# A change to a kernel

A Trainium2 kernel in raw Bass. Each change is traced through the code before it is run; then its result is given, and at the end why.

## The inputs

The reference program's inputs, by name, type and shape:

~~~text
x: float32 [12500, 64]
src: int32 [400000]
dst: int32 [400000]
edge_attr_32: float32 [400000, 32]
L0_gnn_W1: float32 [96, 64]
L0_gnn_b1: float32 [64]
L0_gnn_g1: float32 [64]
L0_gnn_be1: float32 [64]
L0_gnn_W2: float32 [64, 64]
L0_gnn_b2: float32 [64]
L0_gnn_Wu: float32 [128, 64]
L0_gnn_bu: float32 [64]
L0_gnn_gn: float32 [64]
L0_gnn_bn: float32 [64]
L1_gnn_W1: float32 [64, 256]
L1_gnn_b1: float32 [256]
L1_gnn_W2: float32 [256, 64]
L1_gnn_b2: float32 [64]
~~~

## The kernel

This version passes the check below. Parts that the changes do not touch are left out, as marked.

~~~python
import concourse.bass as bass
from concourse import mybir
from contextlib import ExitStack
def build_gnn(nc, x, src, dst, src_rows, dst_rows, dst_heads, head_cols, edge_quads, W1, b1, g1, be1, W2, b2, Wu, bu, gn, bn, M1, c1, M2, c2, out):
    f32, bf16, i32, i16 = mybir.dt.float32, mybir.dt.bfloat16, mybir.dt.int32, mybir.dt.int16
    ALU = mybir.AluOpType
    ACT = mybir.ActivationFunctionType
    X = mybir.AxisListType.X
    EPS = 1e-5
    N, F = x.shape
    ED = W1.shape[0] - F
    BLOCKS, BC = src.shape[1], src.shape[2]
# ... lines 13 to 15 left out
    WIN = 40
    WINDOWS = -(-N // WIN)
    H = M1.shape[1]
    HS = H // 128
    TP = max(t for t in range(1, 129) if N % t == 0)
    T = N // TP
    Q = 4
    CH = 20 if T % 20 == 0 else Q
    CHUNKS = T // CH
    BQ = CH // Q
# ... lines 26 to 30 left out
    NT = -(-N // 128)
    TILES = NT
    DUOS = -(-TILES // 2)
# ... lines 34 to 37 left out
    PARTS = T // UC
    SHARE = 20
    TE = 2 * SHARE
    TL = T - TE
# ... lines 42 to 44 left out
    KC = COLS // 125
    KP = COLS // CHUNKS
    GP = 8
    GPS = 64 // GP
    GW = 128
    assert EB == 8 * 128 and COLS == 125 * KC and (HEAD * KC) % HQ == 0 and COLS % CHUNKS == 0 and TILES == 2 * DUOS
    assert T % UC == 0 and UC % 2 == 0 and FIRST_FREE[-1] < BLOCKS
    assert CHUNKS == BQ and NT <= 98 and 4 * T <= 512 and (BLOCKS - 1) * BC < COLS <= BLOCKS * BC
    assert BC % 4 == 0 and T % CH == 0 and CH % Q == 0 and F == 64 and ED == 32 and TP * Q <= 512
    ctx = ExitStack()
    with ctx:
        def sb(name, shape, dt=f32):
            return ctx.enter_context(nc.sbuf_tensor(name, shape, dt))
        def region(name, size):
            left = [sb(name, [128, size // 4]), 0]
            def view(shape, dt=f32):
                count = 1
                for n in shape[1:]:
                    count *= n
                words = (count * (2 if dt == bf16 else 4) + 3) // 4
                part = left[0][0:shape[0], left[1]:left[1] + words]
                left[1] += words
                assert left[1] <= size // 4, (name, left[1] * 4, size)
                if dt != f32:
                    part = part.bitcast(dt)[:, 0:count]
                if len(shape) > 2:
                    names = "abcd"[:len(shape) - 1]
                    part = part.rearrange(f"p ({' '.join(names)}) -> p {' '.join(names)}",
                                          **{k: n for k, n in zip(names[:-1], shape[1:-1])})
                return part
# ... lines 75 to 77 left out
        def sem(name):
            return ctx.enter_context(nc.semaphore(name))
# ... lines 80 to 82 left out
        xtab = nc.dram_tensor("residual_rows", (N, F), f32, kind="Internal").ap()
        ktab = nc.dram_tensor("source_keys", (E + SLOTS,), f32, kind="Internal").ap()
        etab = nc.dram_tensor("stored_counts_early", (TILES, 2, 128, GW * SHARE), bf16, kind="Internal").ap()
        ltab = nc.dram_tensor("stored_counts_late", (TILES, 128, GW * TL), bf16, kind="Internal").ap()
        cT = sb("cT", [128, N + GW])
# ... lines 88 to 97 left out
        ioh = sb("ioh", [128, 2 * T], bf16)
# ... lines 99 to 109 left out
        m1 = sb("m1", [2 * F, H])
        twin = sb("twin", [128, F])
        c2col = sb("c2col", [128, 1])
        m2 = sb("m2", [128, HS, F])
        gcol = sb("gcol", [128, 2])
        b2col = sb("b2col", [128, 1])
        c1col = sb("c1col", [128, HS])
# ... lines 117 to 119 left out
        ident = sb("ident", [128, 128])
# ... lines 121 to 124 left out
        stat = sb("stat", [TP, 4, CH])
# ... lines 126 to 130 left out
        XB = T * F * 4
        UPD = XB + 5 * CH * F * 4 + 2 * Q * TP * 4
        SETUP = UPD + Q * F * 4
        room = max(SETUP + 4 * (COLS + 1) + 2 * COLS + 2 + 3 * 4 * KP + 1024, XB + 3 * HS * Q * TP * 4,
                   UPD + Q * F * 4 + GW * T * 2, XB + 64384)
        view, again = region("node_buffers", room)
        xs = view([TP, T, F])
        xc = view([TP, CH, F])
        sqc = view([TP, CH, F])
        prow = view([TP, CH, F])
        cols = view([128, 2, Q * TP])
        hpad = view([TP, CH, 2 * F])
        b1q = view([1, Q, F])
# ... lines 144 to 147 left out
        ioh_i = view([128, 2 * T], i32)
        again(XB)
        zn = view([128, UN, BC, F])
        sq = view([128, UN, BC, F])
        msgT = view([128, 2, PAIRS * 128])
        hT = view([128, 2, PAIRS * 128])
        msg = view([128, 2, BC, F])
        STAGES = 3
        stage = view([128, STAGES, 2 * GP * T], bf16)
        PAIR_SLOTS = 4
        low_hot = view([128, PAIR_SLOTS, GP, 128], bf16)
        high_hot = view([128, PAIR_SLOTS, GP, 2 * T], bf16)
        early_counts = [None, view([128, GW * SHARE], bf16)]
        again(XB)
        HB = 3
        hid = view([128, HB, HS, Q * TP])
        feat = view([128, 2, Q * TP])
        again()
# ... lines 166 to 171 stand in the diff
        xu = view([TP, UC, F])
        upd = view([TP, UC, F])
        xuc = view([TP, UC, F])
        xsq = view([TP, UC, F])
        hrow = view([TP, UC, F])
        rest = view([TP, UC, F])
        staged_parts = view([TP, UC, 3, F], bf16)
        buq = view([1, UC // 2, F])
        early_counts[0] = view([128, GW * SHARE], bf16)
        again(XB)
        again(SETUP)
        dst_n1 = view([128, COLS + 1], i32)
        relc = view([128, COLS], bf16)
        part_i = view([128, KP], i32)
# ... lines 186 to 190 left out
        eq23 = [view([128, COLS], bf16) for _ in range(2)]
# ... lines 192 to 194 left out
        view, again = region("edge_buffers", max(3 * F * T * 2, 2 * 4 * BLOCKS * BC + 12 * 1024))
# ... lines 196 to 218 left out
        ps = ctx.enter_context(nc.psum_tensor("ps", [128, 8, 512], f32))
        zp, tp, mp, ag = ([ps[:, 2 * k + i, :] for i in range(2)] for k in range(4))
        x_t = x.rearrange("(t p) f -> p t f", p=TP)
        out_t = out.rearrange("(t p) f -> p t f", p=TP)
        ptab_t = ptab.rearrange("(t p) f -> p t f", p=TP)
        xtab_t = xtab.rearrange("(t p) f -> p t f", p=TP)
# ... lines 225 to 230 left out
        def wait(eng, semaphore, value):
            if not isinstance(value, int) or value > 0:
                eng.wait_ge(semaphore, value)
# ... lines 234 to 245 left out
        def rstd_step(v, k, total, y, t, result=None):
            if k == 0:
                return v.tensor_scalar(total, total, 1.0 / F, EPS, ALU.mult, ALU.add)
            if k == 1:
                return v.tensor_scalar(t.bitcast(i32), total.bitcast(i32), 1, None, ALU.logical_shift_right)
            if k == 2:
                return v.tensor_scalar(y.bitcast(i32), t.bitcast(i32), -1.0, float(0x5F3759DF), ALU.mult, ALU.add)
# ... lines 253 to 256 left out
            return v.scalar_tensor_tensor(y if result is None or k + 1 < RSTD else result, t, 1.5, y, ALU.add, ALU.mult)
# ... lines 258 to 264 left out
        s_x = [sem(f"x_loaded{g}") for g in range(CHUNKS)]
# ... lines 266 to 304 left out
        with nc.Block() as block:
            @block.sync
            def _(sp):
                def load_x(g):
                    sp.dma_start(xs[:, g * CH:(g + 1) * CH, :], x_t[:, g * CH:(g + 1) * CH, :]).then_inc(s_x[g], 16)
# ... lines 310 to 318 left out
                for k in range(2):
                    sp.dma_start(m1[k * F:(k + 1) * F, :], M1).then_inc(s_w, 16)
                sp.dma_start(c2col[0:F, :], c2.unsqueeze(1)).then_inc(s_w, 16)
                sp.dma_start(m2[:, :, :], M2.rearrange("(h p) f -> p h f", p=128)).then_inc(s_w, 16)
                for h in range(HS):
                    sp.dma_start(c1col[:, h:h + 1], c1[h * 128:(h + 1) * 128].unsqueeze(1)).then_inc(s_w, 16)
# ... lines 325 to 334 left out
                for g in range(2, CHUNKS):
# ... lines 336 to 342 left out
                for g in range(CHUNKS):
                    for q in range(BQ):
                        wait(sp, s_prc, BQ * g + q + 1)
                        sp.dma_start(ptab_t[:, g * CH + q * Q:g * CH + (q + 1) * Q, :],
                                     prow[:, q * Q:(q + 1) * Q, :]).then_inc(s_ps[q], 16)
# ... lines 348 to 354 left out
                for q in range(BQ):
                    sp.wait_ge(s_ps[q], 16 * CHUNKS)
                sp.wait_ge(s_pst, 16 * CHUNKS)
                sp.wait_ge(s_pz, 16)
            @block.gpsimd
            def _(pool):
# ... lines 361 to 399 left out
            def _(v):
                v.memset(w2d[:, :], 0.0).then_inc(s_const, 1)
                v.memset(c2col[:, :], 0.0).then_inc(s_const, 1)
# ... lines 403 to 405 left out
                v.memset(cT[:, N:N + GW], 0.0).then_inc(s_const, 1)
# ... lines 407 to 409 left out
                v.tensor_scalar(ident[:, :], iot[:, :], 0.0, None, ALU.is_equal).then_inc(s_const, 1)
# ... lines 411 to 416 left out
                def chunk(g):
                    v.wait_ge(s_x[g], 16)
                    xg = xs[:, g * CH:(g + 1) * CH, :]
                    v.tensor_reduce(stat[:, 0, :], xg, X, ALU.add).then_inc(s_norm, 1)
# ... lines 421 to 426 left out
                    v.tensor_reduce(stat[:, 2, :], sqc[:, :, :], X, ALU.add).then_inc(s_norm, 1)
# ... lines 428 to 431 left out
                def weights():
                    v.wait_ge(s_w, WL)
                    for k, (lo, w) in enumerate(((F, w1n[F:2 * F, :]), (0, b1r[:, :]))
                                              + tuple((i * ED, w1e[i * ED:(i + 1) * ED, i * F:(i + 1) * F]) for i in range(4))):
                        m = wmean[lo:lo + w.shape[0], k:k + 1]
                        v.tensor_reduce(m, w, X, ALU.add).then_inc(s_dstep, 1)
# ... lines 438 to 442 left out
                    v.tensor_copy(b1q[:, :, :], per_tile(b1r[:, :], Q)).then_inc(s_b1, 1)
# ... lines 444 to 469 left out
                def column_keys():
# ... lines 471 to 473 left out
                    for w in range(HEAD):
                        v.tensor_scalar(node[:, w, :], head_k[:, :], float(w), None, ALU.add).then_inc(s_hk, 1)
                    v.wait_ge(s_hk, 1 + HEAD)
                    v.tensor_scalar(node_hi[:, :, :], node[:, :, :], 1.0 / 128, -63.5 / 128, ALU.mult, ALU.add).then_inc(s_hk, 1)
                    v.wait_ge(s_hk, 2 + HEAD)
                    v.tensor_scalar(node_hi[:, :, :], node_hi[:, :, :], float(3 << 22), float(3 << 22),
                                    ALU.add, ALU.subtract).then_inc(s_hk, 1)
                    v.wait_ge(s_hk, 3 + HEAD)
                    v.scalar_tensor_tensor(key_lo[:, :].rearrange("p (w k) -> p w k", w=HEAD), node_hi[:, :, :], -128.0,
                                           node[:, :, :], ALU.mult, ALU.add).then_inc(s_hk, 1)
# ... lines 484 to 527 left out
                for k, least in ((1, HEAD), (3, WIN), (4, SLOTS // 2 + 1)):
                    v.tensor_scalar(worst[:, k:k + 1], worst[:, k:k + 1], 1.0 - least, None, ALU.add).then_inc(s_test, 1)
# ... lines 530 to 540 left out
            def _(a):
                def square(g):
                    wait(a, s_cen, 2 * g + 1)
                    a.activation(sqc[:, :, :], xc[:, :, :], ACT.Square).then_inc(s_sqd, 1)
                def relu(g):
                    wait(a, s_cen, 2 * g + 2)
                    wait(a, s_tr, BQ * g)
                    a.activation(hpad[:, :, F:2 * F], xc[:, :, :], ACT.Relu).then_inc(s_pad, 1)
                def columns(g, q):
                    wait(a, s_tr, BQ * g + q + 1)
                    wait(a, s_cT, BQ * g + max(q - 1, 0))
                    wait(a, s_pr, BQ * g + max(q - 1, 0))
                    a.activation(cols[:, q % 2, :], tp[q % 2][:, 0:Q * TP], ACT.Copy).then_inc(s_cp, 1)
                def table_rows(g, q):
                    wait(a, s_pr, BQ * g + q + 1)
                    wait(a, s_ps[q], 16 * g)
                    a.activation(prow[:, q * Q:(q + 1) * Q, :],
                                 mp[q % 2][0:TP, 0:Q * F].rearrange("p (t f) -> p t f", t=Q),
                                 ACT.Copy).then_inc(s_prc, 1)
                def step(g):
                    last = g - 1
                    for q in range(BQ):
                        if q == min(2, BQ - 1) and g < CHUNKS:
                            square(g)
                        if g > 0:
                            columns(last, q)
                            if q:
                                table_rows(last, q - 1)
                    if g > 0:
                        table_rows(last, BQ - 1)
                    if g < CHUNKS:
                        relu(g)
                a.wait_ge(s_const, 15)
                for g in range(CHUNKS + 1):
                    step(g)
            @block.tensor
            def _(pe):
# ... lines 578 to 580 left out
                def turn(g, q):
                    wait(pe, s_cp, BQ * g + max(q - 1, 0))
                    for t in range(Q):
                        mm = pe.transpose(tp[q % 2][:, t * TP:(t + 1) * TP], hpad[:, q * Q + t, :],
                                          ident[0:TP, 0:TP])
                    mm.then_inc(s_tr, 1)
                def column_counts(w):
                    pe.wait_ge(s_eq, w + 1)
                    for k in range(KC):
                        mm = pe.matmul(zp[1][0:125, w * KC + k:w * KC + k + 1], eqs[w % 4][:, k * 125:(k + 1) * 125],
                                       one_col[:, :], start=True, stop=True)
                    mm.then_inc(s_cnt, 1)
                def column_products(i):
                    last = HEAD * KC // HQ - 1
                    pe.wait_ge(s_hoh, 3 * i + 3)
                    for q in range(HQ):
                        mm = pe.matmul(zp[0][:, 0:NT], hol[:, i % 2, q // 2, :, q % 2], hoh[:, i % 2, q // 2, :, q % 2],
                                       start=(i == 0 and q == 0), stop=(i == last and q == HQ - 1))
                    mm.then_inc(s_hist, 1)
# ... lines 600 to 604 left out
                def chunk(g):
                    wait(pe, s_pad, g + 1)
                    turn(g, 0)
                    for q in range(BQ):
# ... lines 609 to 614 left out
                        for t in range(Q):
                            mm = pe.matmul(mp[q % 2][0:TP, t * F:(t + 1) * F], cols[F:2 * F, q % 2, t * TP:(t + 1) * TP],
                                           w1n[F:2 * F, :], start=False, stop=(t == Q - 1))
                        mm.then_inc(s_pr, 1)
# ... lines 619 to 633 left out
                pe.transpose(ag[0][0:1, 0:128], worst[:, 6:7], ident[:, :]).then_inc(s_wt, 1)
        def gather_column(pool, table, half, j, c, done):
            pool.indirect_dma_start(
                out=gat[:, j, c, :], out_offset=None, in_=table[:, :],
                in_offset=bass.IndirectOffsetOnAxis(ap=idx[:, half, j, c:c + 1], axis=0)).then_inc(done, 16)
# ... lines 639 to 641 left out
        def edge_products(pe, j, o=None):
            o = zp[0] if o is None else o
            for k in range(QUADS):
                mm = pe.matmul(o[:, k * 4 * F:(k + 1) * 4 * F], ea[:, j, k, :], w1e[:, :], start=True, stop=True)
            return mm
        def transposes(pe, j, o=None):
            o = tp[0] if o is None else o
            for k in range(PAIRS):
                mm = pe.transpose(o[:, k * 128:(k + 1) * 128],
# ... lines 651 to 654 left out
        def back_transposes(pe, half):
            for k in range(PAIRS):
                mm = pe.transpose(mp[1][:, k * 128:(k + 1) * 128], msgT[:, half, k * 128:(k + 1) * 128], ident[:, :])
# ... lines 658 to 662 left out
        def window_sums(pe, j, rows_of, to):
            for k in range(PAIRS):
                mm = pe.matmul(to[:, 0:2 * WIN], rows_of[:, 2 * k:2 * k + 2, :].rearrange("p c f -> p (c f)"),
# ... lines 666 to 705 left out
        def flagged(eng):
            return eng.value_load(flag[0:1, 0:1], min_val=0, max_val=1)
# ... lines 708 to 828 left out
        def update_tensor(pe, k, i):
            if i in (0, 2):
                half = i // 2
# ... lines 832 to 837 left out
                for t in range(HALF_U):
                    at = (k * UC + half * HALF_U + t) * TP
                    mm = pe.matmul(upd_bank[0:TP, t * F:(t + 1) * F], cT[:, at:at + TP], wu[:, :],
                                   start=False, stop=(t == HALF_U - 1))
                mm.then_inc(u_u, 1)
            elif i in (22, 24):
                half = (i - 22) // 2
# ... lines 845 to 847 left out
                for m, q in enumerate(PAIRS_U[half]):
                    two = hrow[:, 2 * q:2 * q + 2, :].rearrange("p o f -> p (o f)")
                    mm = pe.transpose(upd_bank[:, m * TP:(m + 1) * TP], two, ident[0:TP, 0:TP])
                mm.then_inc(u_t, 1)
        def update_scalar(a, k, i):
            if i in (0, 2):
                half = i // 2
# ... lines 855 to 873 left out
            elif i in (22, 24):
                half = (i - 22) // 2
# ... lines 876 to 882 left out
        def update_vector(v, k, i):
# ... lines 884 to 906 left out
            elif i == 13:
                wait(v, u_ld, 16 * k + 16)
                wait(v, u_x, 3 * k + 2)
                v.tensor_tensor(xu[:, :, :], xu[:, :, :], xuc[:, :, :], ALU.add).then_inc(u_x, 1)
            elif at == 4:
# ... lines 912 to 915 left out
                v.tensor_reduce(stat[:, 0, 0:UC], of[:, :, :], X, ALU.add).then_inc(u_v, 1)
# ... lines 917 to 922 left out
            elif at == 7:
                wait(v, u_q, 2 * k + (i > 14) + 1)
                v.tensor_reduce(stat[:, 2, 0:UC], xsq[:, :, :], X, ALU.add).then_inc(u_v, 1)
# ... lines 926 to 934 left out
        with nc.Block() as block:
            @block.sync
            def _(sp):
                def step(e, j):
                    s, n = lagged(e, j, 0)
                    if there(n):
                        wait(sp, g_ep, n - UN + 1)
                        load_edges(sp, n, s, g_ea[s])
                    for u in units_at(e, j, STORE):
                        d, at = u // GPS, u % GPS * 2 * GP
                        wait(sp, c_copy, 4 * u + 4)
                        sp.dma_start(etab[d, :, :, at * SHARE:(at + 2 * GP) * SHARE].rearrange("s p k -> p s k"),
                                     stage[:, u % STAGES, 0:2 * GP * TE].rearrange("p (s k) -> p s k", s=2)).then_inc(c_st[u % STAGES], 16)
                        sp.dma_start(ltab[d, :, at * TL:(at + 2 * GP) * TL],
                                     stage[:, u % STAGES, 2 * GP * TE:2 * GP * T]).then_inc(c_st[u % STAGES], 16)
                    i = visit_at(e, j - 1)
                    if i is not None:
                        for k in range(STAGES):
                            wait(sp, c_st[k], 32 * sum(u % STAGES == k for u in range((i // 2 + 1) * GPS)))
                        wait(sp, v_use, i - 1)
                        sp.dma_start(early_counts[i % 2], etab[i // 2, i % 2, :, :]).then_inc(v_load[i % 2], 16)
                    k, i = update_at(e, j - 6)
                    if i < UPDATE_PIECES:
                        update_sync(sp, k, i)
                with sp.If(flagged(sp) == 0):
                    rounds(step, STORE + 3)
                    for k in range(STAGES):
                        sp.wait_ge(c_st[k], 32 * sum(u % STAGES == k for u in range(UNITS)))
            @block.gpsimd
            def _(pool):
                def step(e, j):
                    s, n = lagged(e, j, 0)
                    b = tile_at(e, j, FETCH)
                    if b is not None and b % 2 == 0:
                        d = b // 2
                        wait(pool, c_pair, 1)
                        wait(pool, c_kt, 2 * (d - 1))
                        wait_alone(pool, "gpsimd")
                        pool.indirect_dma_start(
                            out=node_keys[:, d % 2, :, :].rearrange("p k e -> p (k e)").bitcast(f32), out_offset=None,
                            in_=ktab.unsqueeze(1),
                            in_offset=bass.IndirectOffsetOnAxis(ap=pair_off[:, d:d + 1], axis=0)).then_inc(c_gat[d % 2], 16)
                    if there(n):
                        if s == 0:
                            wait(pool, g_idx[j // UN], 16 * (e + 1))
                        wait(pool, g_z, n - AHEAD + 1)
                        wait_alone(pool, "gpsimd")
                        gather(pool, ptab, j // UN, s, g_gat[s])
                with pool.If(flagged(pool) == 0):
                    rounds(step, 0)
            @block.tensor
            def _(pe):
# ... lines 987 to 992 left out
                def pairs(u, part):
# ... lines 994 to 997 left out
                    for i in range(4):
                        k = part * 4 + i
                        mm = pe.matmul(tp[i // 2][:, i % 2 * 2 * T:(i % 2 + 1) * 2 * T], low_hot[:, u % PAIR_SLOTS, k, :],
                                       high_hot[:, u % PAIR_SLOTS, k, :], start=True, stop=True)
                    mm.then_inc(c_use, 1)
                def select_pairs():
                    for k, (of, parity) in enumerate(((off, 0), (deg, 0), (deg, 1))):
                        for h in range(2):
                            mm = pe.matmul(tp[0][h * 64:(h + 1) * 64, k * DUOS:(k + 1) * DUOS], ident[:, parity:128:2],
                                           of[:, h:h + 2 * DUOS - 1:2], start=True, stop=True)
                    mm.then_inc(c_sel, 1)
                def visit(i):
# ... lines 1010 to 1015 left out
                    for t in range(SHARE):
                        mm = pe.matmul(early_bank, early_counts[i % 2][0:TP, t:t + (GW - 1) * SHARE + 1:SHARE],
                                       hparts_early[:, i % 2 * SHARE + t, :, :].rearrange("p k f -> p (k f)"),
                                       start=(t == 0), stop=(t == SHARE - 1))
                    mm.then_inc(v_use, 1)
                def turn_visit(i):
                    wait(pe, v_sum, 2 * i + 2)
                    wait(pe, v_add, i)
                    pe.transpose(early_turned, early_sums[:, i % 2, :], ident[:, :]).then_inc(v_turn, 1)
                def turn_keys(b):
# ... lines 1026 to 1028 left out
                    half = slice(b % 2 * 64, b % 2 * 64 + 64)
                    for k in range(2):
                        mm = pe.matmul(tp[k][:, 4 * T:4 * T + 64], node_keys[:, b // 2 % 2, :, k], identb[:, half], start=True, stop=True)
                    mm.then_inc(c_kt, 1)
# ... lines 1033 to 1090 left out
            def _(a):
                def squares(e, j):
                    half, q = whole_round(e, j, 1)
                    if in_rounds(q):
                        wait(a, g_z, min(q * UN + UN, BLOCKS) if isinstance(q, int) else q * UN + UN)
                        wait(a, g_red, q)
                        a.activation(sq[:, :, :, :].rearrange("p j c f -> p (j c f)"),
                                     zb[:, half, :, :, :].rearrange("p j c f -> p (j c f)"), ACT.Square).then_inc(g_sq, 1)
                        if in_rounds(q + 2):
                            indices_of_round(a, q + 2, half).then_inc(g_idx[half], 16)
                def staged(u, part):
# ... lines 1102 to 1107 left out
                    a.activation(to[:, part], of[:, :, :, 2 * TE:2 * T], ACT.Copy).then_inc(c_copy, 1)
                def copy_keys(b):
                    wait(a, c_kt, b + 1)
                    wait(a, c_hot, (b - 1) * GPS)
                    a.activation(low_key[:, b % 2, :], tp[0][:, 4 * T:4 * T + 64], ACT.Copy).then_inc(c_kc, 1)
                    a.activation(high_key[:, b % 2, :], tp[1][:, 4 * T:4 * T + 64], ACT.Copy).then_inc(c_kc, 1)
                def step(e, j):
# ... lines 1115 to 1117 left out
                    if there(n):
                        wait(a, g_t, n + 1)
                        wait(a, g_m, n + 1 - 2)
                        a.activation(hT[:, s % 2, :], zp[1][:, 0:PAIRS * 128], ACT.Silu,
                                     bias=gcol[:, 1:2], scale=gcol[:, 0:1]).then_inc(g_h, 1)
# ... lines 1123 to 1151 left out
            def _(v):
                def squares_summed(e, j):
                    _, q = whole_round(e, j, 1)
                    if in_rounds(q):
                        wait(v, g_sq, q + 1)
                        wait(v, g_n, q * UN)
                        v.tensor_reduce(st[:, 0, :], sq[:, :, :, :].rearrange("p j c f -> p (j c) f"), X,
                                        ALU.add).then_inc(g_red, 1)
                def chain(e, j, k):
                    _, q = whole_round(e, j, 1)
# ... lines 1162 to 1164 left out
                def z_ready(e, j):
                    s, n = lagged(e, j, 0)
                    if there(n):
# ... lines 1168 to 1170 left out
                        v.tensor_tensor(zb[:, j // UN % 2, s, :, :],
                                        zp[0][:, 0:BC * F].rearrange("p (c f) -> p c f", c=BC),
                                        gat[:, s, :, :], ALU.add).then_inc(g_z, 1)
                def sums_added(e, j):
                    s, n = lagged(e, j, WADD)
                    if there(n):
# ... lines 1177 to 1181 left out
                        if i is not None:
# ... lines 1183 to 1187 left out
                            v.tensor_tensor(sums, sums, early_bank[:, F:2 * F], ALU.add).then_inc(v_one, 1)
                        if turned is not None:
# ... lines 1190 to 1193 left out
                            nodes = cT[0:F, d * GW:(d + 1) * GW]
                            v.tensor_tensor(nodes, nodes, early_turned, ALU.add).then_inc(v_add, 1)
                        if i is not None:
                            wait(v, v_one, 2 * i + 2)
                            v.tensor_tensor(sums, sums, early_bank[:, 2 * F:3 * F], ALU.add).then_inc(v_sum, 2)
# ... lines 1199 to 1214 left out
                def mask(d):
# ... lines 1216 to 1222 left out
                    v.tensor_tensor(high, high, slot_second[:, :], ALU.add).then_inc(c_test, 1)
# ... lines 1224 to 1269 left out
                with v.If(flagged(v) == 0):
# ... lines 1271 to 1274 left out
                    v.tensor_tensor(pair_deg[:, 1, :], pair_deg[:, 0, :], pair_deg[:, 1, :], ALU.add).then_inc(c_msk, 1)
# ... lines 1276 to 1279 left out
        def general(layer, table):
# ... lines 1281 to 1286 left out
            def gsem(name):
                return as_in_first_layer[name] if layer == 0 else sem(f"general{layer}_{name}")
# ... lines 1289 to 1306 left out
            def scalar(a):
                with a.Fori(0, BLOCKS) as n:
                    a.wait_ge(x_done, n + 1)
                    indices(a, n, 0, 0).then_inc(x_idx, 16)
                    if layer == 0:
# ... lines 1312 to 1314 left out
                        a.activation(hT[:, 0, :], tp[0][:, 0:PAIRS * 128], ACT.Silu,
                                     bias=gcol[:, 1:2], scale=gcol[:, 0:1]).then_inc(x_h, 1)
# ... lines 1317 to 1341 left out
            def vector(v):
# ... lines 1343 to 1345 left out
                with v.Fori(0, BLOCKS) as n:
                    v.wait_ge(x_dst, 16 * n + 16)
                    v.memset(wbase[:, :], 0.0).then_inc(x_rel, 1)
                    if layer == 0:
# ... lines 1350 to 1352 left out
                        v.tensor_tensor(z, zp[0][:, 0:BC * F].rearrange("p (c f) -> p c f", c=BC), z,
                                        ALU.add).then_inc(x_z, 1)
                        v.wait_ge(x_sq, n + 1)
                        v.tensor_reduce(st[:, 0, 0:BC], sq[:, 0, :, :], X, ALU.add).then_inc(x_st, 1)
# ... lines 1357 to 1359 left out
                    with v.Fori(0, WINDOWS) as w:
# ... lines 1361 to 1366 left out
                        v.tensor_scalar(wbase[:, :], wbase[:, :], float(WIN), None, ALU.add).then_inc(x_rel, 1)
                        v.wait_ge(x_sum, k + 2)
                        v.wait_ge(x_add, k + 1)
                        to = cT[0:F, bass.ds(w * WIN, WIN)]
# ... lines 1371 to 1376 left out
            with nc.Block() as block:
                @block.sync
                def _(sp):
                    with sp.If(flagged(sp) != 0):
                        sync(sp)
                @block.gpsimd
                def _(pool):
                    with pool.If(flagged(pool) != 0):
                        gpsimd(pool)
                @block.tensor
                def _(pe):
                    with pe.If(flagged(pe) != 0):
                        tensor(pe)
                @block.scalar
                def _(a):
                    with a.If(flagged(a) != 0):
                        scalar(a)
                @block.vector
                def _(v):
                    with v.If(flagged(v) != 0):
                        vector(v)
        general(0, ptab)
        d_load = [sem(f"counts_loaded{s}") for s in range(3)]
        kept = GW * TE
        def load_counts(sp, d):
# ... lines 1402 to 1404 left out
            sp.dma_start(cnt[d % 3][:, kept:GW * T], ltab[d, :, :]).then_inc(d_load[d % 3], 16)
# ... lines 1406 to 1408 left out
        with nc.Block() as block:
            @block.tensor
            def _(pe):
                with pe.If(flagged(pe) != 0):
                    for k in range(PARTS - 1):
                        for i in range(UPDATE_PIECES):
                            update_tensor(pe, k, i)
                for i in range(UPDATE_PIECES):
                    update_tensor(pe, PARTS - 1, i)
            @block.scalar
            def _(a):
                with a.If(flagged(a) != 0):
                    for k in range(PARTS - 1):
                        for i in range(UPDATE_PIECES):
                            update_scalar(a, k, i)
                for i in range(UPDATE_PIECES):
                    update_scalar(a, PARTS - 1, i)
            @block.vector
            def _(v):
                with v.If(flagged(v) != 0):
                    for k in range(PARTS - 1):
                        for i in range(UPDATE_PIECES):
                            update_vector(v, k, i)
                for i in range(UPDATE_PIECES):
                    update_vector(v, PARTS - 1, i)
            @block.sync
            def _(sp):
                with sp.If(flagged(sp) != 0):
                    for k in range(PARTS - 1):
                        for i in range(UPDATE_PIECES):
                            update_sync(sp, k, i)
                update_sync(sp, PARTS - 1, 0)
                sp.wait_ge(u_pst, 16 * (PARTS - 1 - KEPT))
                back = hparts_late[:, 0:TL - UC, :, :].rearrange("p (g t) k f -> p g (t k f)", t=UC)
                sp.dma_start(back, hptab.rearrange("g p r -> p g r")).then_inc(u_back, 16)
                with sp.If(flagged(sp) == 0):
                    for d in range(2):
                        load_counts(sp, d)
                for i in range(1, UPDATE_PIECES):
                    update_sync(sp, PARTS - 1, i)
                sp.wait_ge(u_st, 16 * PARTS)
                sp.wait_ge(u_xst, 16 * PARTS)
                sp.wait_ge(u_back, 16)
                with sp.If(flagged(sp) == 0):
                    for d in range(2):
                        sp.wait_ge(d_load[d], loads_of_slot(d))
        d_sum = sem("tile_summed")
        d_raw = sem("tile_sum_steps")
        d_turn = sem("tile_sums_turned")
        d_add = sem("tile_sums_added")
        wide = [ps[:, k, 0:3 * F] for k in (4, 7)]
# ... lines 1460 to 1472 stand in the diff
                    first = TE if d < VISITED else 0
                    if lo == 0:
                        wait(pe, d_load[d % 3], loads_of_slot(d))
                        wait(pe, d_raw, 3 * (d - 1))
                    for t in range(max(lo, first), hi):
                        if t < TE:
                            of, at, n = cnt[d % 3][0:TP, t // SHARE * GW * SHARE:(t // SHARE + 1) * GW * SHARE], t % SHARE, SHARE
                            h = hparts_early[:, t, :, :]
                        else:
                            of, at, n = cnt[d % 3][0:TP, kept:GW * T], t - TE, TL
                            h = hparts_late[:, t - TE, :, :]
                        mm = pe.matmul(wide[d % 2], of[:, at:at + (GW - 1) * n + 1:n], h.rearrange("p k f -> p (k f)"),
                                       start=(t == first), stop=(t == T - 1))
                    if hi == T:
                        mm.then_inc(d_sum, 1)
                def turn(d):
# ... lines 1489 to 1501 stand in the diff
                    wait(v, d_sum, d + 1)
                    wait(v, d_turn, d - 1)
                    v.tensor_copy(raw[:, d % 2, :], wide[d % 2][:, 0:F]).then_inc(d_raw, 1)
                    for k in range(1, 3):
                        wait(v, d_raw, 3 * d + k)
                        v.tensor_tensor(raw[:, d % 2, :], raw[:, d % 2, :], wide[d % 2][:, k * F:(k + 1) * F], ALU.add).then_inc(d_raw, 1)
                def add_tile(d):
                    wait(v, d_turn, d + 1)
# ... lines 1510 to 1539 stand in the diff
                def hidden(b):
                    wait(pe, e_up, b + 1)
                    wait(pe, e_r, HS * (b - 1))
                    for h in range(HS):
                        half = slice(h * F, (h + 1) * F)
                        pe.matmul(hp[b % 2][h], m1[half, h * 128:(h + 1) * 128], cT[half, nodes(b)],
                                  start=True, stop=True).then_inc(e_h, 1)
                def by_feature(b):
                    wait(pe, e_r, HS * b + HS)
                    wait(pe, e_f, b - 1)
                    for h in range(HS):
                        mm = pe.matmul(byf[b % 2][h * F:(h + 1) * F, :], m2[:, h, :], hid[:, b % HB, h, :], start=True, stop=True)
                    mm.then_inc(e_p, 1)
                def by_node(b):
                    wait(pe, e_f, b + 1)
                    wait(pe, e_x, b - 1)
                    for t in range(Q):
# ... lines 1557 to 1571 stand in the diff
                    wait(a, e_p, b + 1 - HB)
                    for h in range(HS):
                        wait(a, e_h, HS * b + h + 1)
                        a.activation(hid[:, b % HB, h, :], hp[b % 2][h], ACT.Relu, bias=c1col[:, h:h + 1]).then_inc(e_r, 1)
                def features(b):
# ... lines 1577 to 1587 stand in the diff
                    v.tensor_copy(cT[F:2 * F, nodes(b)], cT[0:F, nodes(b)]).then_inc(e_up, 1)
                def result(b):
                    xb = xs[:, b * Q:(b + 1) * Q, :]
# ... lines 1591 to 1611 stand in the diff
def kernel(x, src, dst, edge_attr_32, **weights):
    import numpy as np
    import concourse.bacc as bacc
    from concourse.bass_utils import run_bass_kernel_spmd
    E, ED = edge_attr_32.shape
    edges = 128 * BLOCK_COLUMNS
    blocks = -(-E // edges)
    spare = blocks * edges - E
    arrays = {"x": np.ascontiguousarray(x)}
    src, dst = np.asarray(src), np.asarray(dst)
    nowhere = np.full(spare, 1 << 20, dst.dtype)
    for name, a in (("src", np.append(src, np.zeros(spare, src.dtype))), ("dst", np.append(dst, nowhere))):
        arrays[name] = np.ascontiguousarray(a.reshape(blocks, BLOCK_COLUMNS, 128).transpose(2, 0, 1))
    arrays["src_rows"] = np.ascontiguousarray(src.reshape(128, E // 128))
    following = np.append(dst[E // 128::E // 128], dst.dtype.type(len(x)))
    arrays["dst_rows"] = np.concatenate([dst.reshape(128, E // 128), following[:, None]], axis=1)
    arrays["dst_heads"] = np.ascontiguousarray(np.append(dst, nowhere)[::128].reshape(blocks, BLOCK_COLUMNS))
    arrays["head_cols"] = np.ascontiguousarray(dst[::128].reshape(E // 128 // 125, 125).T)
# ... lines 1630 to 1641 left out
~~~

## The check

Each version is built for the chip and then run in the instruction-level simulator with its race detector on. The run must end, and the outputs must be finite and agree with the reference within bounds. A version can fail by a data race, a semaphore race, a deadlock, NaN or inf, wrong values, a read of memory that it has not written, or a refusal by the build. The simulator fills memory that was never written with NaN and refuses most reads of bytes that still belong to an earlier tile. The race detector takes semaphore waits and drains, with what follows from them, as order. Queue order serves between TensorE's matmuls and transposes, except in the row-tile case below; on another engine it does not order a compute instruction's write after an earlier compute instruction's read, whatever the distance. It also counts as data races, when nothing orders them, two engines on one PSUM bank and 32-partition quadrant, reads included; two matmuls from different row tiles of one tiling mode into one bank and quadrant; and two Pool instructions in which different Q7 cores both read or both write the same 16 partitions, the cores being counted from each operand's start partition. A wait on an engine's compute instruction covers its earlier compute instructions. Most reads of SBUF or PSUM bytes last written under another tensor's name are refused, padding included.

## Change 1, to the kernel above

~~~diff
--- before.py
+++ after.py
@@ -166,6 +166,9 @@
         cnt = [None, None, view([128, GW * T], bf16)]
         cnt[1] = view([128, GW * T], bf16)
         raw = view([128, 2, F])
+        hid_one = view([128, HS, Q * TP])
+        feat_one = view([128, Q * TP])
+        res = view([TP, 2, Q, F])
         again(room - GW * T * 2)
         cnt[0] = view([128, GW * T], bf16)
         again()
@@ -1460,13 +1463,53 @@
         turned = ps[0:F, 5, 0:GW]
         agl = ps[:, 6, :]
         LEAD = TE + TL // 4
+        e_up = sem("mlp_columns_copied_up")
+        e_two = sem("mlp_two_identities_ready")
+        e_h = sem("mlp_hidden_products")
+        e_r = sem("mlp_hidden_ready")
+        e_p = sem("mlp_products_by_feature")
+        e_f = sem("mlp_features_ready")
+        e_o = sem("mlp_products_turned")
+        e_ld = [sem(f"residual_loaded{g}") for g in range(CHUNKS)]
+        e_x = sem("result_ready")
+        e_st = [sem(f"result_stored{k}") for k in range(2)]
+        BATCHES = T // Q
+        last_tile = [((b + 1) * Q * TP - 1) // GW for b in range(BATCHES)]
+        hp_one = [ps[:, h, 0:Q * TP] for h in range(HS)]
+        byf_one = ps[:, 2, 0:Q * TP]
+        op_one = ps[0:TP, 3, 0:Q * F]
+        def nodes(b):
+            return slice(b * (Q * TP), (b + 1) * (Q * TP))
+        def batch_at(d, later):
+            return last_tile.index(d - later) if d - later in last_tile else None
         with nc.Block() as block:
             @block.sync
             def _(sp):
+                def load_batch(b):
+                    wait(sp, e_st[b % 2], 16 * (b // 2))
+                    sp.dma_start(res[:, b % 2, :, :], xtab_t[:, b * Q:(b + 1) * Q, :]).then_inc(e_ld[b % 2], 16)
+                def store_batch(b):
+                    wait(sp, e_x, b + 1)
+                    sp.dma_start(out_t[:, b * Q:(b + 1) * Q, :], res[:, b % 2, :, :]).then_inc(e_st[b % 2], 16)
                 with sp.If(flagged(sp) == 0):
                     for d in range(2, TILES):
                         wait(sp, d_sum, d - 2)
                         load_counts(sp, d)
+                        b = batch_at(d, 9)
+                        if b is not None:
+                            store_batch(b)
+                        b = batch_at(d, 3)
+                        if b is not None:
+                            load_batch(b)
+                    for d in range(TILES, TILES + 9):
+                        b = batch_at(d, 9)
+                        if b is not None:
+                            store_batch(b)
+                        b = batch_at(d, 3)
+                        if b is not None:
+                            load_batch(b)
+                    for k in range(2):
+                        sp.wait_ge(e_st[k], 16 * len(range(k, BATCHES, 2)))
             @block.tensor
             def _(pe):
                 def product(d, lo, hi):
@@ -1489,13 +1532,50 @@
                     wait(pe, d_raw, 3 * d + 3)
                     wait(pe, d_add, d)
                     pe.transpose(turned, raw[:, d % 2, :], ident[:, :]).then_inc(d_turn, 1)
+                def hidden(b):
+                    wait(pe, e_up, b + 1)
+                    wait(pe, e_r, HS * b)
+                    for h in range(HS):
+                        half = slice(h * F, (h + 1) * F)
+                        pe.matmul(hp_one[h], m1[half, h * 128:(h + 1) * 128], cT[half, nodes(b)],
+                                  start=True, stop=True).then_inc(e_h, 1)
+                def by_feature(b):
+                    wait(pe, e_r, HS * b + HS)
+                    wait(pe, e_f, b)
+                    for h in range(HS):
+                        mm = pe.matmul(byf_one[h * F:(h + 1) * F, :], m2[:, h, :], hid_one[:, h, :], start=True, stop=True)
+                    mm.then_inc(e_p, 1)
+                def by_node(b):
+                    wait(pe, e_f, b + 1)
+                    wait(pe, e_x, b)
+                    for t in range(Q):
+                        mm = pe.matmul(op_one[:, t * F:(t + 1) * F], feat_one[:, t * TP:(t + 1) * TP], twin[:, :],
+                                       start=True, stop=True)
+                    mm.then_inc(e_o, 1)
                 with pe.If(flagged(pe) == 0):
-                    for d in range(TILES):
-                        product(d, 0, LEAD)
-                        if d > 0:
+                    pe.wait_ge(e_two, 1)
+                    for d in range(TILES + 5):
+                        if d < TILES:
+                            product(d, 0, LEAD)
+                        if 0 < d <= TILES:
                             turn(d - 1)
-                        product(d, LEAD, T)
-                    turn(TILES - 1)
+                        if d < TILES:
+                            product(d, LEAD, T)
+                        for later, stage_of in ((4, by_node), (3, by_feature), (2, hidden)):
+                            b = batch_at(d, later)
+                            if b is not None:
+                                stage_of(b)
+            @block.scalar
+            def _(a):
+                with a.If(flagged(a) == 0):
+                    for b in range(BATCHES):
+                        wait(a, e_p, b)
+                        for h in range(HS):
+                            wait(a, e_h, HS * b + h + 1)
+                            a.activation(hid_one[:, h, :], hp_one[h], ACT.Relu, bias=c1col[:, h:h + 1]).then_inc(e_r, 1)
+                        wait(a, e_p, b + 1)
+                        wait(a, e_o, b)
+                        a.activation(feat_one[:, :], byf_one, ACT.Identity, bias=c2col[:, :]).then_inc(e_f, 1)
             @block.vector
             def _(v):
                 def sum_parts(d):
@@ -1510,30 +1590,32 @@
                     wait(v, d_add, d)
                     to = cT[0:F, d * GW:(d + 1) * GW]
                     v.tensor_tensor(to, to, turned, ALU.add).then_inc(d_add, 1)
+                def up(b):
+                    wait(v, d_add, last_tile[b] + 1)
+                    v.tensor_copy(cT[F:2 * F, nodes(b)], cT[0:F, nodes(b)]).then_inc(e_up, 1)
+                def result(b):
+                    wait(v, e_ld[b % 2], 16 * (b // 2 + 1))
+                    wait(v, e_o, b + 1)
+                    v.tensor_tensor(res[:, b % 2, :, :], res[:, b % 2, :, :], op_one.rearrange("p (t f) -> p t f", t=Q),
+                                    ALU.add).then_inc(e_x, 1)
                 with v.If(flagged(v) == 0):
-                    for d in range(TILES):
-                        if d > 0:
+                    v.tensor_tensor(twin[:, :], ident[:, 0:F], ident[:, F:2 * F], ALU.add).then_inc(e_two, 1)
+                    for d in range(TILES + 6):
+                        if 0 < d <= TILES:
                             add_tile(d - 1)
-                        sum_parts(d)
-                    add_tile(TILES - 1)
+                            b = batch_at(d, 1)
+                            if b is not None:
+                                up(b)
+                        if d < TILES:
+                            sum_parts(d)
+                        b = batch_at(d, 5)
+                        if b is not None:
+                            result(b)
         general(1, htab)
-        e_up = sem("mlp_columns_copied_up")
-        e_two = sem("mlp_two_identities_ready")
-        e_h = sem("mlp_hidden_products")
-        e_r = sem("mlp_hidden_ready")
-        e_p = sem("mlp_products_by_feature")
-        e_f = sem("mlp_features_ready")
-        e_o = sem("mlp_products_turned")
-        e_ld = [sem(f"residual_loaded{g}") for g in range(CHUNKS)]
-        e_x = sem("result_ready")
-        e_st = sem("result_stored")
         hp = [[ps[:, HS * k + h, 0:Q * TP] for h in range(HS)] for k in range(2)]
         byf = [ps[:, 4 + k, 0:Q * TP] for k in range(2)]
         op = [ps[0:TP, 6 + k, 0:Q * F] for k in range(2)]
-        BATCHES = T // Q
         assert HS == 2
-        def nodes(b):
-            return slice(b * (Q * TP), (b + 1) * (Q * TP))
         with nc.Block() as block:
             @block.tensor
             def _(pe):
@@ -1557,15 +1639,16 @@
                         mm = pe.matmul(op[b % 2][:, t * F:(t + 1) * F], feat[:, b % 2, t * TP:(t + 1) * TP], twin[:, :],
                                        start=True, stop=True)
                     mm.then_inc(e_o, 1)
-                pe.wait_ge(e_two, 1)
-                hidden(0)
-                for b in range(BATCHES):
-                    if b + 1 < BATCHES:
-                        hidden(b + 1)
-                    by_feature(b)
-                    if b > 0:
-                        by_node(b - 1)
-                by_node(BATCHES - 1)
+                with pe.If(flagged(pe) != 0):
+                    pe.wait_ge(e_two, 1)
+                    hidden(0)
+                    for b in range(BATCHES):
+                        if b + 1 < BATCHES:
+                            hidden(b + 1)
+                        by_feature(b)
+                        if b > 0:
+                            by_node(b - 1)
+                    by_node(BATCHES - 1)
             @block.scalar
             def _(a):
                 def relu(b):
@@ -1577,11 +1660,12 @@
                     wait(a, e_p, b + 1)
                     wait(a, e_o, b - 1)
                     a.activation(feat[:, b % 2, :], byf[b % 2], ACT.Identity, bias=c2col[:, :]).then_inc(e_f, 1)
-                relu(0)
-                for b in range(BATCHES):
-                    if b + 1 < BATCHES:
-                        relu(b + 1)
-                    features(b)
+                with a.If(flagged(a) != 0):
+                    relu(0)
+                    for b in range(BATCHES):
+                        if b + 1 < BATCHES:
+                            relu(b + 1)
+                        features(b)
             @block.vector
             def _(v):
                 def up(b):
@@ -1591,21 +1675,23 @@
                     wait(v, e_ld[b * Q // CH], 16)
                     wait(v, e_o, b + 1)
                     v.tensor_tensor(xb, xb, op[b % 2].rearrange("p (t f) -> p t f", t=Q), ALU.add).then_inc(e_x, 1)
-                up(0)
-                v.tensor_tensor(twin[:, :], ident[:, 0:F], ident[:, F:2 * F], ALU.add).then_inc(e_two, 1)
-                up(1)
-                for b in range(BATCHES):
-                    if b + 2 < BATCHES:
-                        up(b + 2)
-                    result(b)
+                with v.If(flagged(v) != 0):
+                    up(0)
+                    v.tensor_tensor(twin[:, :], ident[:, 0:F], ident[:, F:2 * F], ALU.add).then_inc(e_two, 1)
+                    up(1)
+                    for b in range(BATCHES):
+                        if b + 2 < BATCHES:
+                            up(b + 2)
+                        result(b)
             @block.sync
             def _(sp):
-                for g in range(CHUNKS):
-                    sp.dma_start(xs[:, g * CH:(g + 1) * CH, :], xtab_t[:, g * CH:(g + 1) * CH, :]).then_inc(e_ld[g], 16)
-                for b in range(BATCHES):
-                    wait(sp, e_x, b + 1)
-                    sp.dma_start(out_t[:, b * Q:(b + 1) * Q, :], xs[:, b * Q:(b + 1) * Q, :]).then_inc(e_st, 16)
-                sp.wait_ge(e_st, 16 * BATCHES)
+                with sp.If(flagged(sp) != 0):
+                    for g in range(CHUNKS):
+                        sp.dma_start(xs[:, g * CH:(g + 1) * CH, :], xtab_t[:, g * CH:(g + 1) * CH, :]).then_inc(e_ld[g], 16)
+                    for b in range(BATCHES):
+                        wait(sp, e_x, b + 1)
+                        sp.dma_start(out_t[:, b * Q:(b + 1) * Q, :], xs[:, b * Q:(b + 1) * Q, :]).then_inc(e_st[0], 16)
+                    sp.wait_ge(e_st[0], 16 * BATCHES)
 BLOCK_COLUMNS = 8
 INPUTS = ["x", "src", "dst", "src_rows", "dst_rows", "dst_heads", "head_cols", "edge_quads", "L0_gnn_W1", "L0_gnn_b1", "L0_gnn_g1", "L0_gnn_be1", "L0_gnn_W2", "L0_gnn_b2",
           "L0_gnn_Wu", "L0_gnn_bu", "L0_gnn_gn", "L0_gnn_bn", "L1_gnn_W1", "L1_gnn_b1", "L1_gnn_W2", "L1_gnn_b2"]
~~~

### Trace

1. The diff, hunk by hunk.
- Views: `hid_one`, `feat_one` and `res` follow `raw` in `node_buffers`.
- Semaphores move ahead of `general(1, htab)`; `e_st` becomes two. PSUM views: `hp_one` banks 0 and 1, `byf_one` bank 2, `op_one` bank 3.
- SP: `load_batch` and `store_batch` enter the tile loop, with a tail of nine steps.
- PE: `hidden`, `by_feature` and `by_node` enter the tile loop. ACT gets a new program.
- DVE: `twin` is written ahead of the loop; `up` and `result` enter the loop.
- Last block: every engine's code goes under `flagged != 0`, and its stores use `e_st[0]`.

2. Sizes. `CHUNKS == BQ` with CH 20 gives T = 100. `NT <= 98`, even tile count and the TP rule fit N = 12500, TP = 125, TILES = 98. With `HS == 2`, a batch is 500 nodes and BATCHES = 25. `last_tile` is 3, 7, 11, 15, ..., 89 (b=22), 93 (b=23), 97 (b=24). Neighbours differ by 3 or 4 and alternate entries by 7 or 8.

3. Do the new views meet `cnt[0]`? `cnt[2]` takes bytes 0-25600, `cnt[1]` 25600-51200, `raw` 512 to 51712, `hid_one` 4000 to 55712, `feat_one` 2000 to 57712, `res` 2048 to 59760. `room` is at least XB + 64384 = 89984, so `cnt[0]` begins at 64384 or later. The gap is at least 4624 bytes. A larger `room` only widens it. All are views of one tensor, so no foreign name is read.

4. Are these bytes live from earlier? The older views there belong to earlier blocks. `load_counts` for d = 2 already overwrites the low bytes here with `wait(sp, d_sum, 0)`, which emits no wait, so the passing code relies on the boundary between blocks. `update_sync` stores are waited for with `u_st` and `u_xst` at 16 * PARTS, so `xtab` is fully written before any `load_batch`.

5. PSUM. The tile loop uses banks 4 and 7 (`wide`) and 5 (`turned`). The MLP takes 0, 1, 2 and 3, with no sharing. Bank 0: `hidden(b)` waits `e_r >= 2b`, both relus of b-1. Within a batch ACT may read bank 0 while PE writes bank 1; different banks. Bank 2: `by_feature(b)` waits `e_f >= b`, so the earlier read is done. Bank 3: `by_node(b)` waits `e_x >= b`, so DVE has finished result b-1. Each reader waits for `e_h`, `e_p` or `e_o` of its own batch.

6. Row tiles: `hidden` with h = 0 uses rows 0-63 and writes bank 0; h = 1 uses rows 64-127 and writes bank 1. No bank sees both. `by_feature` and `by_node` contract over 128 rows. The two `by_feature` outputs occupy different quadrants of bank 2. The four `by_node` products use disjoint columns, each complete with `start=True, stop=True`; the Trainium skill's PSUM page says the first-matmul flag clears bits, not data, so finished columns survive.

7. Single-buffered SBUF. ACT writes `hid_one` for b after `wait(a, e_p, b)`, meaning `by_feature(b-1)` has read it. It writes `feat_one` after `wait(a, e_o, b)`, so `by_node(b-1)` has read it. For b = 0 these need no wait. PE reads after `e_r >= 2b+2` and `e_f >= b+1`. Sound at b = 0, 12 and 24 alike.

8. `cT`. Could `up(b)` copy unfinished sums? It waits `d_add >= last_tile[b] + 1`. For b = 0 that is 4, after tiles 0-3, columns 0-511; the batch needs 0-499. For b = 24 it is 98, columns up to 12543, needed 12000-12499. Later adds write only tiles above `last_tile[b]`, thus columns outside those `hidden(b)` reads; no write after read arises there. `hidden` waits `e_up`, whose copy itself waited on `d_add`, so both halves are ordered.

9. PE order, b = 0: step 4 turns tile 3, step 5 runs `hidden`, step 6 `by_feature`, step 7 `by_node`. Hidden(1) is at step 9. With the smallest gap, 3, the next `hidden` is at L+5, after `by_node` at L+4. PE waits on `e_up` at L+2, while DVE does `up` at its step L+1 and needs only `turn(L)`, issued at PE step L+1. No circle. Tail: b = 24 runs at 99, 100 and 101, below 103; `turn(97)` and `add_tile(97)` occur at step 98 exactly once.

10. DVE `result(b)` sits at L+5, for b = 24 at 102, below 104. It waits for `by_node(b)` from PE step L+4. Can PE be stuck before that for DVE? Product(L+4) needs `d_raw >= 3(L+3)`, produced by `sum_parts(L+2)`, which precedes it. ACT needs only PE products of the same or earlier batches.

11. SP. Load b is at L+3, store b at L+9. Load 2 at 14 waits `e_st[0] >= 16`; store 0 was issued at 12. Load 24 at 100 waits `e_st[0] >= 192`, from stores 0 to 22; store 22 is at 98. Alternate batches are at least 7 apart, so the load at L+10 or later follows the store at L+9. Does a blocking store starve the counts? At step d = L+9 it needs `result` at DVE step L+5, whose products need tiles at most L+5, while SP has already issued L+9. No deadlock. The final store is at 106, the last trip of the tail.

12. Semaphore races on `e_ld[k]` and `e_st[k]`: could two DMAs fill one count? Load b+2 waits for the full store b, which waited `e_x`, which followed load b. One DMA per semaphore is in flight, as the skill's DMA page demands. The ends, 208 and 192, match 13 and 12 stores. DVE writes `res` only after that chain, so the older store has read it.

13. `twin`: written by the first DVE instruction under the If, PE waits `e_two`. `m1`, `m2`, `c1col` and `c2col` were loaded in the first block; the old MLP read them with no wait of its own, and the intervening `general(1)` does nothing when the flag is 0. Whether an earlier block waits for every such load is in left-out lines, but the old reads rested on the same thing.

14. Operands: 500 fp32 columns take 2000 of 2048 bytes. ACT and DVE read fp32 PSUM, and DVE `result` has one PSUM input and one SBUF input. No Pool use. One semaphore is added; the total is not formable from the printed lines.

15. Flag nonzero: the last block keeps its old order, with 25 stores on `e_st[0]` and 400 waited for. The two MLP programs exclude each other, so no count carries over.

16. Weighing: no printed line leads to a fault. The riskiest access is the reuse of `res` by DMA, closed by `wait(sp, e_st[b % 2], 16 * (b // 2))`; next is the `cT` read beside running adds, closed by `wait(v, d_add, last_tile[b] + 1)`. What remains is the unseen semaphore total. The forecast is a pass.

Verdict before the run: it passes the check (chance of passing: 87 in 100).

### Result

The version passed the check. It also gave the right result on a Trainium2 chip.

## Why change 1 passed

A near version deadlocked:

~~~text
DeadlockException: Deadlock detected!
simulate(): machine quiescent with 7 timeline(s) still parked — deadlock:
  Core 0: SP waits for an instruction of its own.
  The program has branches, so an instruction said to be still to come may never run.
  Core 0: SP is stuck at I-72387 (DMACopy, kernel.py:1490): result_stored0 (Sem234) is 0 and must be >= 16. SP I-72391 (DMACopy, kernel.py:1493) would add 16, but comes 2 instructions after this wait, on the same engine; 37 more instructions would add to it.
[cut]
~~~

From that version to this one:

~~~diff
--- before.py
+++ after.py
@@ -1499,10 +1499,14 @@
                         if b is not None:
                             store_batch(b)
-                        b = batch_at(d, 0)
+                        b = batch_at(d, 3)
                         if b is not None:
                             load_batch(b)
-                    for b in range(BATCHES):
-                        if last_tile[b] + 9 >= TILES:
+                    for d in range(TILES, TILES + 9):
+                        b = batch_at(d, 9)
+                        if b is not None:
                             store_batch(b)
+                        b = batch_at(d, 3)
+                        if b is not None:
+                            load_batch(b)
                     for k in range(2):
                         sp.wait_ge(e_st[k], 16 * len(range(k, BATCHES, 2)))
~~~

SP issues in program order, so each wait in `load_batch` must be met by a store issued earlier. `load_batch(b)` has `wait(sp, e_st[b % 2], 16 * (b // 2))`, and only `store_batch` raises that semaphore while the flag is 0. Stores run at `last_tile[b] + 9`. With `batch_at(d, 3)`, load b+2 runs at `last_tile[b + 2] + 3`. Alternate entries of `last_tile` differ by 7 or 8, so the load falls at least one step after the store it needs: store 0 at d = 12, load 2 at d = 14.

The near version used `batch_at(d, 0)`. Load 2 then came at d = 11, needing `result_stored0` at 16, while store 0 stood at d = 12 behind it. The message says so: the semaphore "is 0 and must be >= 16", and the adder comes "2 instructions after this wait, on the same engine". The named pair is likely load 2 and store 0. Its 37 further adders fit 12 more even stores and the 25 of the other branch. The rule comes from the code and the message. The tail also had to change: load 24 now falls at d = 100, past `range(2, TILES)`, and the added `load_batch` there issues it after store 22 at d = 98.

The trace in hindsight. The forecast was right. Step 11 decided it: load 2 at 14 after store 0 at 12, load 24 at 100 after store 22 at 98, final store at 106, all recounted. Step 4 rests on left-out lines for which store `u_xst` counts, and step 13 for the weight loads. Step 14 left the semaphore total open; the build accepted it. The simulator's pass clears both of those reads for that run, and the chip's right result is separate evidence. The flag-nonzero branch of step 15 is argued from code only; no printed result says that it ran.

To carry over. When loads into double-buffered storage wait on stores issued by the same in-order queue, compute the step of load b+2 and of store b for the smallest spacing and for the tail, and check that the store is issued first.
